# A change to a kernel

A Trainium2 kernel in raw Bass for eight cores. Each change is traced through the code before it is run; then its result is given, and at the end why.

## The inputs

From the reference program:

~~~python
kernel_name = 'mk_seq_preln_d1_jaxref_1024_8365d5'
def setup_inputs(seed: int = 0):
    np.random.seed(seed)
    _w = jnp.asarray
    def _L0_attn_setup():
        import jax, jax.numpy as jnp
        import numpy as np
        HEADS = 16
        DIMS = [64, 64, 64, 64]
        EPS = 0.0001
        P_POW = 2
        def _cdist(Q, K):
            q2 = jnp.sum(Q * Q, axis=-1)
            k2 = jnp.sum(K * K, axis=-1)
            qk = jnp.einsum('hbtd,hbsd->hbts', Q, K)
            d2 = q2[..., :, None] + k2[..., None, :] - 2.0 * qk
            return jnp.sqrt(jnp.maximum(d2, 0.0))
        key = jax.random.key(seed)
        ks = jax.random.split(key, 4)
        b, t, d_in = (2, 2048, 1024)
        d_proj = HEADS * sum(DIMS)
        X = jax.random.normal(ks[0], (b, t, d_in), dtype=jnp.float32)
        W_in = jax.random.normal(ks[1], (d_in, d_proj), dtype=jnp.float32) * d_in ** (-0.5)
        b_in = jnp.zeros((d_proj,), dtype=jnp.float32)
        W_out = jax.random.normal(ks[2], (HEADS * DIMS[2], d_in), dtype=jnp.float32) * (HEADS * DIMS[2]) ** (-0.5)
        b_out = jnp.zeros((d_in,), dtype=jnp.float32)
        return {'X': X, 'W_in': W_in, 'b_in': b_in, 'W_out': W_out, 'b_out': b_out}
    _L0_attn_in = _L0_attn_setup()
    def _L0_ffn_setup():
        import jax, jax.numpy as jnp
        import numpy as np
        key = jax.random.key(seed)
        kx, kw = jax.random.split(key)
        x = jax.random.normal(kx, (32, 4096, 1024), dtype=jnp.float32)
        weight = jax.random.normal(kw, (1024, 1024), dtype=jnp.float32) * 0.01
        return {'x': x, 'weight': weight}
    _L0_ffn_in = _L0_ffn_setup()
    _d = {
        "L0_attn_X": _L0_attn_in["X"],
        "L0_attn_W_in": _L0_attn_in["W_in"],
        "L0_attn_b_in": _L0_attn_in["b_in"],
        "L0_attn_W_out": _L0_attn_in["W_out"],
        "L0_attn_b_out": _L0_attn_in["b_out"],
        "L0_ffn_weight": _L0_ffn_in["weight"],
    }
    _x0 = _d["L0_attn_X"]
    _d["L0_attn_X"] = jax.random.normal(jax.random.fold_in(jax.random.key(seed), 1), (4, 4096, 1024), dtype=_x0.dtype)
    del _x0
    return _d
~~~

## The kernel

This version passes the check below. Lines that stand in the diff are not repeated here, as marked.

~~~python
import contextlib
import numpy as np
import concourse.bass as bass
import concourse.mybir as mybir
from concourse.bass_utils import run_bass_kernel_spmd
from concourse.alu_op_type import AluOpType as ALU
AF = mybir.ActivationFunctionType
F32 = mybir.dt.float32
BF16 = mybir.dt.bfloat16
B, T, D = 4, 4096, 1024
HEADS = 16
TOWN = 2048
SLEN = 4096
NPAIR = HEADS // 2
NCH = D // 128
NT = SLEN // 128
NTO = TOWN // 128
EPS = 1e-4
LNEPS = 1e-5
NU = HEADS * 64
UPP = 128
NACC = HEADS * 4
GPP = 24
# ... lines 24 to 30 stand in the diff
    h = u // 64
    return h, (u // 16) % 4, u % 16
# ... lines 33 to 41 stand in the diff
    identb_h = nc.dram_tensor("identb", [128, 128], BF16, kind="ExternalInput").ap()
    cst_h = nc.dram_tensor("cst", [128, 4], F32, kind="ExternalInput").ap()
    esum_h = nc.dram_tensor("esum", [128, 36], F32, kind="ExternalInput").ap()
    y_h = nc.dram_tensor("y", [TOWN, D], F32, kind="ExternalOutput").ap()
    base = nc.sbuf_base
    top = [((base + 63) // 64) * 64]
    def at(name, shape, dtype, offset):
        return nc.alloc_sbuf_tensor_at(name, shape, dtype, offset=offset)
    def place(nbytes):
        o = top[0]
        top[0] += nbytes
        return o
    o_xnt = place(65536)
    o_st = place(12288)
    o_w = place(8192)
    o_v = [place(2 * VROW), place(2 * VROW)]
    o_k = [place(8192), place(8192)]
    o_q = [place(4096), place(4096)]
    o_h = place(28672)
# ... lines 61 to 74 stand in the diff
    Hp = [at(f"Hp{i}", [128, TOWN], BF16, o_h + 4096 * i) for i in range(NPAIR - 1)]
    Hp.append(at("Hp7", [128, TOWN], BF16, o_xnt + 61440))
    yr = at("yr", [128, YB * 2048], F32, o_yr)
    wr = [at(f"wr{i}", [128, 1024], BF16, o_yr + 4096 * i) for i in range(2 * YB)]
# ... lines 79 to 86 stand in the diff
    nc.const_aps.register(F32, LNEPS, cst[:, 1:2])
    nc.const_aps.register(F32, EPS * EPS, cst[:, 2:3])
    xst = [at(f"xst{i}", [128, D], F32, o_yr + 4096 * i) for i in range(4)]
    xn = [at(f"xn{i}", [128, D], BF16, o_yr + 16384 + 2048 * i) for i in range(2)]
# ... lines 91 to 103 stand in the diff
    es = contextlib.ExitStack()
    pS = [es.enter_context(nc.psum_tensor(f"pS{i}", [128, 1024], F32)) for i in range(2)]
    pA = [es.enter_context(nc.psum_tensor(f"pA{i}", [128, 512], F32)) for i in range(2)]
    pp = es.enter_context(nc.psum_tensor("pp", [128, 1024], F32))
    ppb = [pp[:, 0:512], pp[:, 512:1024]]
    pT0 = [pS[0][:, 0:512].bitcast(BF16), pS[0][:, 512:1024].bitcast(BF16)]
    pT1 = [pA[0][:].bitcast(BF16), pA[1][:].bitcast(BF16)]
    def sem(name):
        return es.enter_context(nc.semaphore(name))
    s_cst = sem("cst_loaded")
    s_xld = [sem(f"x_loaded{i}") for i in range(4)]
    s_ms = sem("ones_set")
    s_bn = sem("bn")
    s_rstd = sem("rstd")
# ... lines 118 to 127 stand in the diff
    s_kq = [sem("kq0"), sem("kq1")]
    s_S = sem("scores")
    s_p1 = sem("p1")
    s_p2 = sem("p2")
    s_p3 = sem("p3")
    s_sq = sem("squares")
    s_av = sem("av")
    s_se = sem("rowinv")
    s_n = sem("normalised")
    s_h = sem("h_done")
# ... lines 138 to 144 stand in the diff
    s_o = sem("outproj")
    s_x1 = sem("x1")
    s_bn2 = sem("bn2")
    s_rstd2 = sem("rstd2")
    s_xn2 = sem("xn2")
    s_pt2 = sem("pt2")
    s_x2t = sem("x2t")
    s_f = sem("ffn")
    s_y = sem("y_done")
    s_out = sem("stored")
    def pro_group(t):
        n, i = t // 4 - 1, t % 4
        if n < 0:
            return None
        if n < 4:
            return "KVQG"[i], n
        return ("KV"[i], n) if i < 2 else None
    PRO = [pro_group(t) for t in range(NT + 2)]
    PRO_IDX = {}
# ... lines 164 to 169 stand in the diff
    def group_of(gi):
        if gi < 8:
            return "K", gi
        if gi < 12:
            return "Q", gi - 8
        if gi < 20:
            return "V", gi - 12
# ... lines 177 to 198 stand in the diff
                sync.wait_ge(s_hl, 2 * q + 2)
                for part in range(2):
                    c0 = part * 512
                    sync.dma_start(out=Kh[hp][64 + part:65 + part, :].rearrange("o (g n) -> o g n", n=512),
# ... lines 203 to 216 stand in the diff
            sync.dma_start(out=xt[t][:], in_=x_h[t * 128:(t + 1) * 128, :]).then_inc(s_xt[t], 16)
        sync.wait_ge(s_S, NU)
        sync.wait_ge(s_av, NU)
        sync.dma_start(out=boutb[:], in_=bout_h).then_inc(s_bo, 16)
        for t in range(7, NTO):
            sync.dma_start(out=xt[t][:], in_=x_h[t * 128:(t + 1) * 128, :]).then_inc(s_xt[t], 16)
        for t in range(NTO):
            sync.wait_ge(s_y, 2 * t + 2)
            sync.dma_start(out=y_h[t * 128:(t + 1) * 128, :], in_=xt[t][:]).then_inc(s_out, 16)
# ... lines 226 to 245 stand in the diff
        for t in range(NT + 2):
            if t < NT:
                tensor.wait_ge(s_xn, t + 1)
                if t >= 2:
# ... lines 250 to 275 stand in the diff
            if u % 64 == 0:
                tensor.wait_ge(s_kq[hp], 96 * (h // 2 + 1))
            if u >= 2:
                tensor.wait_ge(s_p2, u - 1)
            else:
                tensor.wait_ge(s_xnt, NT)
            for k in range(2):
                s = 2 * g + k
                i = tensor.matmul(pS[u % 2][:, k * 512:(k + 1) * 512],
                                  Kh[hp][:, s * 128:(s + 1) * 128],
# ... lines 286 to 327 stand in the diff
                tensor.wait_ge(s_hl, 2)
                tensor.wait_ge(s_ms, 6)
            v = Vs[(h // 2) % 2]
            for k in range(2):
                s = 2 * g + k
                i = tensor.matmul(pA[n % 2][:], v[:, s * 192 + 64 * hp:s * 192 + 64 * hp + 128],
                                  wr[u % (2 * YB)][:, k * 512:(k + 1) * 512],
                                  start=(s == 0), stop=(s == NT - 1))
            i.then_inc(s_av, 1)
        for u in range(NU + LAG):
            if u < NU:
                scores(u)
                if u // UPP + 1 < NPAIR:
                    splice(u // UPP + 1, u % UPP - B0)
            if u >= LAG:
                weighted_v(u - LAG)
        def out_proj(t):
            if t == 0:
                tensor.wait_ge(s_wo, 16)
                tensor.wait_ge(s_h, NACC)
                tensor.wait_ge(s_p2, NU)
            if t >= 2:
                tensor.wait_ge(s_x1, t - 1)
            for half in range(2):
                for p in range(NPAIR):
                    i = tensor.matmul(pS[t % 2][:, half * 512:(half + 1) * 512],
                                      Hp[p][:, t * 128:(t + 1) * 128],
                                      woutb[:, p * D + half * 512:p * D + (half + 1) * 512],
                                      start=(p == 0), stop=(p == NPAIR - 1))
# ... lines 357 to 369 stand in the diff
            if t == 0:
                tensor.wait_ge(s_sg, NCH)
            for half in range(2):
                if t >= 1:
                    tensor.wait_ge(s_y, 2 * t - 1 + half)
                for c in range(NCH):
                    i = tensor.matmul(ppb[half], xn2T[t % 2][:, c * 128:(c + 1) * 128],
                                      sgn[:, c * D + half * 512:c * D + (half + 1) * 512],
                                      start=(c == 0), stop=(c == NCH - 1))
                i.then_inc(s_f, 1)
        out_proj(0)
        out_proj(1)
        for t in range(NTO):
            transpose_x(t)
            if t + 2 < NTO:
                out_proj(t + 2)
            ffn(t)
    def vector_prog(vector):
        def norm(t):
            vector.wait_ge(s_rstd, t + 1)
            vector.wait_ge(s_bn, 3 * t + 3)
            if t >= 2:
# ... lines 392 to 417 stand in the diff
                vector.wait_ge(s_kq[0], 96 * q)
                vector.wait_ge(s_kq[1], 96 * q)
            vector.tensor_scalar(out=hl[:, 0:512], in0=src[0:24, :], scalar1=cst[0:24, 3:4], scalar2=None,
                                 op0=ALU.mult).then_inc(s_hl, 1)
            vector.wait_ge(s_hl, 2 * q + 1)
            vector.scalar_tensor_tensor(out=hl[:, 512:1024], in0=src[0:24, :], scalar=cst[0:24, 3:4],
                                        in1=hl[:, 0:512], op0=ALU.mult, op1=ALU.subtract).then_inc(s_hl, 1)
        for i in range(2):
# ... lines 426 to 434 stand in the diff
                    vector.bn_stats(out=bns[t % 2][:, 6 * half:6 * half + 6],
                                    in_=xst[t % 4][:, 512 * half:512 * (half + 1)]).then_inc(s_bn, 1)
                vector.wait_ge(s_bn, 3 * t + 2)
# ... lines 438 to 447 stand in the diff
            o = (u % (2 * YB)) * 1024
            vector.scalar_tensor_tensor(out=yr[:, o:o + 1024], in0=yr[:, o:o + 1024], scalar=0.5 / EPS,
                                        in1=pS[u % 2][:], op0=ALU.add, op1=ALU.mult).then_inc(s_p2, 1)
# ... lines 451 to 470 stand in the diff
            acc = pA[n % 2][a0:a0 + 64, :]
            if step == 0:
                vector.wait_ge(s_se, n + 1)
                vector.tensor_tensor(out=acc, in0=acc, in1=sE[a0:a0 + 64, :], op=ALU.mult).then_inc(s_n, 1)
            elif step == 1:
                vector.wait_ge(s_n, 2 * n + 1)
                vector.tensor_tensor(out=acc, in0=acc, in1=sE[a0:a0 + 64, :], op=ALU.mult).then_inc(s_n, 1)
# ... lines 478 to 484 stand in the diff
                second(u)
            if u < NU - UPP:
                splice(u // UPP + 1, u % UPP - B0)
            k = u - 18 - LAG
            if k >= 0 and k % 16 < 3 and k // 16 < NACC:
                normalise(k // 16, k % 16)
        def stats(t):
            vector.wait_ge(s_o, t + 1)
            vector.wait_ge(s_xb, t + 1)
            vector.tensor_tensor(out=xt[t][:], in0=pS[t % 2][:], in1=xt[t][:], op=ALU.add).then_inc(s_x1, 1)
            vector.wait_ge(s_x1, t + 1)
            for half in range(2):
                vector.bn_stats(out=bns2[t % 2][:, 6 * half:6 * half + 6],
                                in_=xt[t][:, 512 * half:512 * (half + 1)]).then_inc(s_bn2, 1)
            vector.wait_ge(s_bn2, 3 * t + 2)
            vector.bn_aggr(out=mv[t % 2][:], in_=bns2[t % 2][:]).then_inc(s_bn2, 1)
            vector.wait_ge(s_bn2, 3 * t + 3)
            vector.wait_ge(s_rstd2, t + 1)
            if t >= 2:
                vector.wait_ge(s_pt2, t - 1)
            vector.tensor_scalar(out=xn2[t % 2][:], in0=xt[t][:], scalar1=mv[t % 2][:, 0:1],
                                 scalar2=rs[t % 2][:], op0=ALU.subtract, op1=ALU.mult).then_inc(s_xn2, 1)
        def finish_tile(t):
            for half in range(2):
                vector.wait_ge(s_f, 2 * t + half + 1)
                vector.tensor_tensor(out=xt[t][:, half * 512:(half + 1) * 512], in0=ppb[half],
                                     in1=xt[t][:, half * 512:(half + 1) * 512], op=ALU.add).then_inc(s_y, 1)
        stats(0)
        for t in range(1, NTO):
            stats(t)
            finish_tile(t - 1)
        finish_tile(NTO - 1)
# ... lines 517 to 535 stand in the diff
                scalar.wait_ge(s_av, u - 2 * YB + 1)
            else:
                scalar.wait_ge(s_xn, NT)
                scalar.wait_ge(s_pt, NT)
            o = (u % (2 * YB)) * 1024
            scalar.activation(out=yr[:, o:o + 1024], in_=pS[u % 2][:],
                              func=AF.Abs_reciprocal_sqrt).then_inc(s_p1, 1)
        def third(u):
            scalar.wait_ge(s_p2, u + 1)
            o = (u % (2 * YB)) * 1024
            scalar.activation(out=yr[:, o:o + 1024], in_=yr[:, o:o + 1024], func=AF.Abs_reciprocal_sqrt,
                              bias=EPS * EPS, scale=2.0 * EPS).then_inc(s_p3, 1)
        def row_inverse(n):
            hp = (n // 4) % 2
            a0, r0 = 64 * hp, 64 * (1 - hp)
            prev = n - 1 if n % 4 else n - 5
            scalar.wait_ge(s_av, 16 * n + 16)
            if prev >= 0:
                scalar.wait_ge(s_n, 2 * prev + 2)
            scalar.activation(out=sE[a0:a0 + 64, :], in_=pA[n % 2][r0:r0 + 64, :], func=AF.Abs_reciprocal_sqrt,
                              bias=EPS).then_inc(s_se, 1)
        for u in range(NU + DRAIN):
            if u < NU:
                first(u)
            if 1 <= u <= NU:
                third(u - 1)
            if u >= 16 + LAG and (u - 16 - LAG) % 16 == 0 and (u - 16 - LAG) // 16 < NACC:
                row_inverse((u - 16 - LAG) // 16)
        scalar.wait_ge(s_wf, 16)
        scalar.wait_ge(s_av, NU)
        for c in range(NCH):
            scalar.activation(out=sgn[:, c * D:(c + 1) * D], in_=wffn[:, c * D:(c + 1) * D],
                              func=AF.Sign).then_inc(s_sg, 1)
        for t in range(NTO):
            scalar.wait_ge(s_bn2, 3 * t + 3)
            if t >= 2:
                scalar.wait_ge(s_xn2, t - 1)
            scalar.activation(out=rs[t % 2][:], in_=mv[t % 2][:, 1:2], func=AF.Abs_reciprocal_sqrt,
                              bias=LNEPS).then_inc(s_rstd2, 1)
            scalar.wait_ge(s_pt2, t + 1)
            if t >= 2:
# ... lines 577 to 602 stand in the diff
            gpsimd.tensor_tensor(out=wr[u % (2 * YB)][:], in0=yr[:, o:o + 1024], in1=yr[:, o:o + 1024],
                                 op=ALU.mult).then_inc(s_sq, 1)
        for u in range(NU + DRAIN):
            if SQD <= u < NU + SQD:
# ... lines 607 to 620 stand in the diff
            gpsimd.tensor_tensor(out=xt[t][:], in0=xt[t][:], in1=boutb[:], op=ALU.add).then_inc(s_xb, 1)
    with es:
        with nc.Block() as block:
            block.sync(sync_prog)
            block.tensor(tensor_prog)
            block.vector(vector_prog)
            block.scalar(scalar_prog)
            block.gpsimd(gpsimd_prog)
    return nc
_NC_CACHE = None
def kernel(L0_attn_X, L0_attn_W_in, L0_attn_b_in, L0_attn_W_out, L0_attn_b_out, L0_ffn_weight):
    global _NC_CACHE
    X = np.asarray(L0_attn_X, dtype=np.float32)
    W_in = np.asarray(L0_attn_W_in, dtype=np.float32)
    b_in = np.asarray(L0_attn_b_in, dtype=np.float32)
    W_out = np.asarray(L0_attn_W_out, dtype=np.float32)
# ... lines 637 to 647 stand in the diff
    identb = np.eye(128, dtype=np.float32).astype(ml_dtypes.bfloat16)
    cstv = np.zeros((128, 4), dtype=np.float32)
    cstv[:, 0] = EPS
    cstv[:, 1] = LNEPS
    cstv[:, 2] = EPS * EPS
    guard = 1.0 + 2.0 ** -16
    for hp in range(2):
        cstv[12 * hp:12 * hp + 8, 3] = guard
        cstv[12 * hp + 8:12 * hp + 12, 3] = 0.25 * guard
    esum = np.zeros((128, 36), dtype=np.float32)
    esum[0:64, 11] = 1.0
    esum[64:128, 23] = 1.0
    if _NC_CACHE is None:
        _NC_CACHE = build_nc()
    nc = _NC_CACHE
    in_maps = []
    for c in range(8):
# ... lines 665 to 671 stand in the diff
    out = np.empty((B, T, D), dtype=np.float32)
    for c in range(8):
        b, half = c // 2, c % 2
        out[b, half * TOWN:(half + 1) * TOWN, :] = res.results[c]["y"]
    return out
~~~

## The check

Each version is built for the chip and then run in the instruction-level simulator with its race detector on. The run must end, and the outputs must be finite and agree with the reference within bounds. A version can fail by a data race, a semaphore race, a deadlock, NaN or inf, wrong values, a read of memory that it has not written, or a refusal by the build. The simulator fills memory that was never written with NaN and refuses most reads of bytes that still belong to an earlier tile.

## Change 1, to the kernel above

~~~diff
--- before.py
+++ after.py
@@ -24,7 +24,7 @@
 YB = 5
 LAG = 7
 SQD = 2
-B0 = 12
+B0 = 3
 DRAIN = 48
 VROW = NT * 192
 def unit(u):
@@ -33,9 +33,9 @@
 def build_nc():
     nc = bass.Bass("TRN2", target_bir_lowering=False)
     x_h = nc.dram_tensor("x", [SLEN, D], F32, kind="ExternalInput").ap()
-    win_h = nc.dram_tensor("w_in", [NPAIR, 128, NCH * 512], F32, kind="ExternalInput").ap()
-    bqkg_h = nc.dram_tensor("b_qkg", [128, 3 * NPAIR], F32, kind="ExternalInput").ap()
-    bv_h = nc.dram_tensor("b_v", [NPAIR, 128, 128], F32, kind="ExternalInput").ap()
+    wkq_h = nc.dram_tensor("w_kq", [NPAIR, 128, NCH * 256], F32, kind="ExternalInput").ap()
+    wvg_h = nc.dram_tensor("w_vg", [NPAIR, 128, NCH * 256], F32, kind="ExternalInput").ap()
+    bias_h = nc.dram_tensor("b_kqvg", [128, 4 * NPAIR], F32, kind="ExternalInput").ap()
     wout_h = nc.dram_tensor("w_out", [128, NCH * D], F32, kind="ExternalInput").ap()
     bout_h = nc.dram_tensor("b_out", [128, D], F32, kind="ExternalInput").ap()
     wffn_h = nc.dram_tensor("w_ffn", [128, NCH * D], F32, kind="ExternalInput").ap()
@@ -61,14 +61,17 @@
     o_yr = place(YB * 8192)
     o_sq = place(4096)
     o_se = place(2048)
-    o_bv = place(512)
-    o_bqkg = place(96)
+    o_vt = place(1024)
+    o_bias = place(128)
+    o_bq2 = place(32)
+    o_ident = place(256)
     o_cst = place(32)
     o_esum = place(160)
     o_lns = place(128)
     XnT = at("XnT", [128, NCH * SLEN], BF16, o_xnt)
     st = at("st", [128, SLEN + TOWN], BF16, o_st)
-    Wp = at("Wp", [128, NCH * 512], BF16, o_w)
+    Wkq = at("Wkq", [128, NCH * 256], BF16, o_w)
+    Wvg = at("Wvg", [128, NCH * 256], BF16, o_w + 4096)
     Vs = [at(f"Vs{i}", [128, VROW], BF16, o_v[i]) for i in range(2)]
     Kh = [at(f"Kh{i}", [68, SLEN], BF16, o_k[i]) for i in range(2)]
     Qh = [at(f"Qh{i}", [68, TOWN], BF16, o_q[i]) for i in range(2)]
@@ -79,8 +82,10 @@
     sq = at("sq", [128, 1024], F32, o_sq)
     hl = at("hl", [24, 1024], BF16, o_sq)
     sE = at("sE", [128, 512], F32, o_se)
-    bv = at("bv", [128, 128], F32, o_bv)
-    bqkg = at("bqkg", [128, 3 * NPAIR], F32, o_bqkg)
+    vt = at("vt", [128, 512], BF16, o_vt)
+    bias = at("bias", [128, 4 * NPAIR], F32, o_bias)
+    bq2 = at("bq2", [128, 1], F32, o_bq2)
+    ident = at("ident", [128, 128], BF16, o_ident)
     cst = at("cst", [128, 4], F32, o_cst)
     esum = at("esum", [128, 36], F32, o_esum)
     nc.const_aps.register(F32, EPS, cst[:, 0:1])
@@ -91,13 +96,11 @@
     bns = [at(f"bns{i}", [128, 12], F32, o_yr + 20480 + 64 * i) for i in range(2)]
     mv = [at(f"mv{i}", [128, 2], F32, o_lns + 32 * i) for i in range(2)]
     rs = [at(f"rs{i}", [128, 1], F32, o_lns + 64 + 32 * i) for i in range(2)]
-    ident0 = at("ident0", [128, 128], BF16, o_yr + 24576)
     woutb = at("woutb", [128, NCH * D], BF16, o_xnt)
     wffn = at("wffn", [128, NCH * D], F32, o_xnt + 16384)
     sgn = at("sgn", [128, NCH * D], BF16, o_yr + 16384)
     xt = [at(f"xt{i}", [128, D], F32, o_st + 4096 * i) for i in range(NTO)]
     boutb = at("boutb", [128, D], F32, o_yr + 12288)
-    ident1 = at("ident1", [128, 128], BF16, o_sq)
     xn2 = [at(f"xn2{i}", [128, D], BF16, o_yr + 2048 * i) for i in range(2)]
     xn2T = [at(f"xn2T{i}", [128, D], BF16, o_yr + 4096 + 2048 * i) for i in range(2)]
     bns2 = [at(f"bns2{i}", [128, 12], F32, o_yr + 8192 + 64 * i) for i in range(2)]
@@ -118,10 +121,16 @@
     s_xn = sem("xn")
     s_pt = sem("pt")
     s_xnt = sem("xnt")
-    s_w = sem("w_loaded")
-    s_bv = sem("bv_loaded")
+    s_wkq = sem("wkq_loaded")
+    s_wvg = sem("wvg_loaded")
     s_pp = sem("proj_done")
+    s_e0 = sem("first_pair_evac")
+    s_v0 = sem("first_pair_v")
     s_ppf = sem("proj_evac")
+    s_vt = sem("v_transposed")
+    s_v = sem("v_ready")
+    s_kc = sem("k_copied")
+    s_bq = sem("bq2")
     s_ksq = sem("k_squared")
     s_ksum = sem("k_summed")
     s_hl = sem("hl")
@@ -138,7 +147,6 @@
     s_wo = sem("wout_loaded")
     s_wf = sem("wffn_loaded")
     s_bo = sem("bout_loaded")
-    s_id = sem("ident_loaded")
     s_xt = [sem(f"xt_loaded{i}") for i in range(NTO)]
     s_xb = sem("xb")
     s_sg = sem("sgn")
@@ -164,6 +172,8 @@
     for g in PRO:
         if g is not None:
             PRO_IDX[g] = len(PRO_IDX)
+    PRO_ORDER = [g for g in PRO if g is not None]
+    PRO_V = [g for g in PRO if g is not None and g[0] == "V"]
     PRO_SUMS = [g for g in PRO if g is not None and g[0] in "KQ"]
     def row_of(kind, n):
         return n if kind == "K" else 8 + n
@@ -177,22 +187,22 @@
         return "G", gi - 20
     def sync_prog(sync):
         sync.dma_start(out=cst[:], in_=cst_h).then_inc(s_cst, 16)
-        sync.dma_start(out=ident0[:], in_=identb_h).then_inc(s_cst, 16)
+        sync.dma_start(out=ident[:], in_=identb_h).then_inc(s_cst, 16)
         for t in range(NT):
             if t >= 4:
                 sync.wait_ge(s_xn, t - 3)
             sync.dma_start(out=xst[t % 4][:], in_=x_h[t * 128:(t + 1) * 128, :]).then_inc(s_xld[t % 4], 16)
             if t == 3:
-                sync.dma_start(out=bqkg[:], in_=bqkg_h).then_inc(s_cst, 16)
+                sync.dma_start(out=bias[:], in_=bias_h).then_inc(s_cst, 16)
                 sync.dma_start(out=esum[:], in_=esum_h).then_inc(s_cst, 16)
-                sync.dma_start(out=bv[:], in_=bv_h[0]).then_inc(s_bv, 16)
         for q in range(NPAIR):
             for hp in range(2):
                 a0 = 64 * hp
-                sync.wait_ge(s_ppf, GPP if q == 0 else GPP * q + 12)
                 if q >= 1:
+                    sync.wait_ge(s_ppf, GPP * (q - 1) + 12)
                     sync.wait_ge(s_S, UPP * (q - 1) + 64 * (hp + 1))
                 else:
+                    sync.wait_ge(s_e0, GPP)
                     sync.wait_ge(s_ms, 6)
                 sync.dma_start(out=Kh[hp][0:64, :], in_=st[a0:a0 + 64, 0:SLEN]).then_inc(s_kq[hp], 16)
                 sync.dma_start(out=Qh[hp][0:64, :], in_=st[a0:a0 + 64, SLEN:SLEN + TOWN]).then_inc(s_kq[hp], 16)
@@ -203,14 +213,10 @@
                                    in_=hl[12 * hp:12 * hp + 8, c0:c0 + 512]).then_inc(s_kq[hp], 16)
                     sync.dma_start(out=Qh[hp][66 + part:67 + part, :].rearrange("o (g n) -> o g n", n=512),
                                    in_=hl[12 * hp + 8:12 * hp + 12, c0:c0 + 512]).then_inc(s_kq[hp], 16)
-            if q + 1 < NPAIR:
-                sync.wait_ge(s_ppf, GPP * (q + 1))
-                sync.dma_start(out=bv[:], in_=bv_h[q + 1]).then_inc(s_bv, 16)
-        sync.wait_ge(s_ppf, GPP * NPAIR)
+        sync.wait_ge(s_ppf, GPP * (NPAIR - 1))
         sync.dma_start(out=wffn[:], in_=wffn_h).then_inc(s_wf, 16)
         sync.wait_ge(s_kq[0], 96 * NPAIR)
         sync.wait_ge(s_kq[1], 96 * NPAIR)
-        sync.dma_start(out=ident1[:], in_=identb_h).then_inc(s_id, 16)
         for t in range(7):
             if t == 5:
                 sync.wait_ge(s_av, UPP * (NPAIR - 1))
@@ -226,20 +232,16 @@
         sync.wait_ge(s_out, 16 * NTO)
     def tensor_prog(tensor):
         def project(kind, n, dst, c):
-            j0 = {"K": 0, "Q": 128, "G": 256}[kind]
-            return tensor.matmul(dst, Wp[:, c * 512 + j0:c * 512 + j0 + 128],
-                                 XnT[:, c * SLEN + n * 512:c * SLEN + (n + 1) * 512],
+            w = Wkq if kind in "KQ" else Wvg
+            j0 = c * 256 + (0 if kind in "KV" else 128)
+            return tensor.matmul(dst, w[:, j0:j0 + 128], XnT[:, c * SLEN + n * 512:c * SLEN + (n + 1) * 512],
                                  start=(c == 0), stop=(c == NCH - 1))
-        def project_v(t, dst):
-            k = t % 4
-            for c in range(NCH):
-                i = tensor.matmul(dst[:, k * 128:(k + 1) * 128],
-                                  XnT[:, c * SLEN + t * 128:c * SLEN + (t + 1) * 128],
-                                  Wp[:, c * 512 + 384:c * 512 + 512],
-                                  start=(c == 0), stop=(c == NCH - 1))
-            return i
-        def rowsum(dst, q, m, row):
-            tensor.wait_ge(s_ksq, m + 1 if q == 0 else 12 + 6 * (q - 1) + m // 2 + 1)
+        def turn_v(dst):
+            for k in range(4):
+                i = tensor.transpose(dst.bitcast(BF16)[:, k * 128:(k + 1) * 128],
+                                     vt[:, k * 128:(k + 1) * 128], ident[:])
+            i.then_inc(s_vt, 1)
+        def rowsum(dst, m, row):
             tensor.matmul(dst[0:24, :], esum[:, 11 - row:35 - row], sq[:, (m % 2) * 512:(m % 2) * 512 + 512],
                           start=(m == 0), stop=(m == 11)).then_inc(s_ksum, 1)
         tensor.wait_ge(s_cst, 64)
@@ -250,26 +252,31 @@
                     tensor.wait_ge(s_xnt, t - 1)
                 for c in range(NCH):
                     i = tensor.transpose(pT0[t % 2][:, c * 128:(c + 1) * 128],
-                                         xn[t % 2][:, c * 128:(c + 1) * 128], ident0[:])
+                                         xn[t % 2][:, c * 128:(c + 1) * 128], ident[:])
                 i.then_inc(s_pt, 1)
             if PRO[t] is not None:
                 kind, n = PRO[t]
                 k = PRO_IDX[PRO[t]]
-                tensor.wait_ge(s_w, 16)
+                tensor.wait_ge(s_wkq, 16)
+                tensor.wait_ge(s_wvg, 16)
                 tensor.wait_ge(s_xnt, 4 * n + 4)
                 if k >= 2:
-                    tensor.wait_ge(s_ppf, k - 1)
-                if kind == "V":
-                    for tt in range(4 * n, 4 * n + 4):
-                        i = project_v(tt, ppb[k % 2])
-                else:
-                    for c in range(NCH):
-                        i = project(kind, n, ppb[k % 2], c)
+                    tensor.wait_ge(s_e0, k - 1)
+                if k >= 2 and PRO_ORDER[k - 2] in PRO_V:
+                    tensor.wait_ge(s_v0, PRO_V.index(PRO_ORDER[k - 2]) + 1)
+                for c in range(NCH):
+                    i = project(kind, n, ppb[k % 2], c)
                 i.then_inc(s_pp, 1)
+            if t >= 1 and PRO[t - 1] in PRO_V:
+                k = PRO_IDX[PRO[t - 1]]
+                tensor.wait_ge(s_e0, k + 1)
+                turn_v(ppb[k % 2])
             if t >= 4 and PRO[t - 4] in PRO_SUMS:
                 m = PRO_SUMS.index(PRO[t - 4])
-                rowsum(pA[0], 0, m, row_of(*PRO[t - 4]))
-        rowsum(pA[0], 0, 11, row_of(*PRO_SUMS[11]))
+                tensor.wait_ge(s_ksq, m + 1)
+                rowsum(pA[0], m, row_of(*PRO[t - 4]))
+        tensor.wait_ge(s_ksq, 12)
+        rowsum(pA[0], 11, row_of(*PRO_SUMS[11]))
         def scores(u):
             h, qc, g = unit(u)
             hp = h % 2
@@ -286,42 +293,64 @@
                                   Qh[hp][:, qc * 512:(qc + 1) * 512], start=True, stop=True)
             i.then_inc(s_S, 1)
         def splice(q, j):
+            g0 = GPP * (q - 1)
             if 0 <= j < 48:
                 gi, quarter = j // 4, j % 4
                 kind, n = group_of(gi)
                 if quarter == 0:
                     if gi == 0:
-                        tensor.wait_ge(s_w, 16 * (q + 1))
+                        tensor.wait_ge(s_wkq, 16 * (q + 1))
                         tensor.wait_ge(s_hl, 2 * q)
-                    tensor.wait_ge(s_ppf, GPP * q + max(0, gi - 1))
+                    if q >= 2 or gi >= 2:
+                        tensor.wait_ge(s_ppf, g0 + max(0, gi - 1))
+                    else:
+                        tensor.wait_ge(s_v0, 8)
                 for c in range(2 * quarter, 2 * quarter + 2):
                     i = project(kind, n, ppb[gi % 2], c)
                 if quarter == 3:
                     i.then_inc(s_pp, 1)
-            if 48 <= j < 84 and j % 6 < 2:
-                m = 2 * ((j - 48) // 6) + j % 6
+            if 49 <= j < 73 and j % 2 == 1:
+                m = (j - 49) // 2
                 if m == 0:
-                    tensor.wait_ge(s_ppf, GPP * q + 11)
-                rowsum(ppb[0], q, m, m)
-            if 49 <= j < 109:
-                gi, quarter = 12 + (j - 49) // 5, (j - 49) % 5
+                    tensor.wait_ge(s_ppf, g0 + 12)
+                else:
+                    tensor.wait_ge(s_ksq, 12 * q + m)
+                tensor.matmul(ppb[1], ident[:], st[:, m * 512:(m + 1) * 512],
+                              start=True, stop=True).then_inc(s_kc, 1)
+            if 52 <= j < 76 and j % 2 == 0:
+                m = (j - 52) // 2
+                tensor.wait_ge(s_ksq, 12 * q + m + 1)
+                rowsum(ppb[0], m, m)
+            if 76 <= j < 124:
+                gi, quarter = 12 + (j - 76) // 4, j % 4
                 kind, n = group_of(gi)
+                bank = ppb[(gi + 1) % 2]
                 if quarter == 0:
-                    tensor.wait_ge(s_ppf, GPP * q + gi)
-                if quarter < 4:
-                    if kind == "V":
-                        i = project_v(4 * n + quarter, ppb[1])
+                    if gi == 12:
+                        tensor.wait_ge(s_wvg, 16 * (q + 1))
+                        tensor.wait_ge(s_ksq, 12 * q + 12)
+                    elif gi == 13:
+                        tensor.wait_ge(s_hl, 2 * q + 2)
+                    elif gi < 22:
+                        tensor.wait_ge(s_v, 8 * (q - 1) + gi - 13)
                     else:
-                        for c in range(2 * quarter, 2 * quarter + 2):
-                            i = project(kind, n, ppb[1], c)
-                    if quarter == 3:
-                        i.then_inc(s_pp, 1)
+                        tensor.wait_ge(s_ppf, g0 + gi - 1)
+                for c in range(2 * quarter, 2 * quarter + 2):
+                    i = project(kind, n, bank, c)
+                if quarter == 3:
+                    i.then_inc(s_pp, 1)
+            if 81 <= j <= 109 and (j - 81) % 4 == 0:
+                n = (j - 81) // 4
+                tensor.wait_ge(s_ppf, g0 + 13 + n)
+                turn_v(ppb[(n + 1) % 2])
         def weighted_v(u):
             h, qc, g = unit(u)
             hp, n = h % 2, u // 16
             tensor.wait_ge(s_sq, u + 1)
-            if u % 128 == 0:
-                tensor.wait_ge(s_ppf, GPP * (h // 2 + 1))
+            if u == 0:
+                tensor.wait_ge(s_v0, 8)
+            elif u % UPP == 0:
+                tensor.wait_ge(s_v, 8 * (h // 2))
             if g == 0 and n >= 2:
                 tensor.wait_ge(s_h, n - 1)
             if u == 0:
@@ -357,13 +386,11 @@
             i.then_inc(s_o, 1)
         def transpose_x(t):
             tensor.wait_ge(s_xn2, t + 1)
-            if t == 0:
-                tensor.wait_ge(s_id, 16)
             if t >= 2:
                 tensor.wait_ge(s_x2t, t - 1)
             for c in range(NCH):
                 i = tensor.transpose(pT1[t % 2][:, c * 128:(c + 1) * 128],
-                                     xn2[t % 2][:, c * 128:(c + 1) * 128], ident1[:])
+                                     xn2[t % 2][:, c * 128:(c + 1) * 128], ident[:])
             i.then_inc(s_pt2, 1)
         def ffn(t):
             tensor.wait_ge(s_x2t, t + 1)
@@ -392,26 +419,32 @@
                 vector.wait_ge(s_pt, t - 1)
             vector.tensor_scalar(out=xn[t % 2][:], in0=xst[t % 4][:], scalar1=mv[t % 2][:, 0:1],
                                  scalar2=rs[t % 2][:], op0=ALU.subtract, op1=ALU.mult).then_inc(s_xn, 1)
-        def evac(q, k, kind, n, src):
-            vector.wait_ge(s_pp, k + 1)
-            if kind == "K":
-                vector.tensor_scalar(out=st[:, n * 512:(n + 1) * 512], in0=src,
-                                     scalar1=bqkg[:, 3 * q:3 * q + 1], scalar2=None,
+        def evac(q, gi, src):
+            kind, n = group_of(gi)
+            b0 = 4 * q + "KQVG".index(kind)
+            dst = {"K": st[:, n * 512:(n + 1) * 512], "Q": st[:, SLEN + (n % 4) * 512:SLEN + (n % 4 + 1) * 512],
+                   "V": vt[:], "G": Hp[q][:, (n % 4) * 512:(n % 4 + 1) * 512]}[kind]
+            vector.wait_ge(s_pp, GPP * q + gi + 1)
+            if kind == "Q":
+                vector.tensor_scalar(out=dst, in0=src, scalar1=bias[:, b0:b0 + 1], scalar2=-2.0,
+                                     op0=ALU.add, op1=ALU.mult).then_inc(s_ppf, 1)
+            else:
+                vector.tensor_scalar(out=dst, in0=src, scalar1=bias[:, b0:b0 + 1], scalar2=None,
                                      op0=ALU.add).then_inc(s_ppf, 1)
-            elif kind == "Q":
-                vector.tensor_scalar(out=st[:, SLEN + n * 512:SLEN + (n + 1) * 512], in0=src,
-                                     scalar1=bqkg[:, 3 * q + 1:3 * q + 2], scalar2=-2.0,
-                                     op0=ALU.add, op1=ALU.mult).then_inc(s_ppf, 1)
-            elif kind == "G":
-                vector.tensor_scalar(out=Hp[q][:, n * 512:(n + 1) * 512], in0=src,
-                                     scalar1=bqkg[:, 3 * q + 2:3 * q + 3], scalar2=None,
-                                     op0=ALU.add).then_inc(s_ppf, 1)
-            else:
-                vector.tensor_tensor(
-                    out=Vs[q % 2][:, n * 768:(n + 1) * 768].rearrange("p (t k e) -> p t k e", k=3, e=64)[:, :, 0:3:2, :],
-                    in0=src.rearrange("p (t k e) -> p t k e", k=2, e=64),
-                    in1=bv[:].rearrange("p (k e) -> p k e", k=2).unsqueeze(1).broadcast_to([128, 4, 2, 64]),
-                    op=ALU.add).then_inc(s_ppf, 1)
+        def place_v(q, n, src):
+            vector.wait_ge(s_vt, 8 * q + n + 1)
+            vector.tensor_copy(
+                out=Vs[q % 2][:, n * 768:(n + 1) * 768].rearrange("p (t k e) -> p t k e", k=3, e=64)[:, :, 0:3:2, :],
+                in_=src.bitcast(BF16)[:, 0:512].rearrange("p (t k e) -> p t k e", k=2, e=64)).then_inc(s_v, 1)
+        def k_square(q, m):
+            vector.wait_ge(s_kc, 12 * (q - 1) + m + 1)
+            if m == 0:
+                vector.wait_ge(s_kq[0], 96 * q)
+                vector.wait_ge(s_kq[1], 96 * q)
+            elif m >= 2:
+                vector.wait_ge(s_ksum, 12 * q + m - 1)
+            vector.tensor_tensor(out=sq[:, (m % 2) * 512:(m % 2) * 512 + 512], in0=ppb[1],
+                                 in1=st[:, m * 512:(m + 1) * 512], op=ALU.mult).then_inc(s_ksq, 1)
         def hi_lo(q, src):
             vector.wait_ge(s_ksum, 12 * (q + 1))
             if q >= 1:
@@ -426,9 +459,7 @@
             vector.memset(Vs[i][:].rearrange("p (t c) -> p t c", c=192)[:, :, 64:128], 1.0).then_inc(s_ms, 1)
             vector.memset(Kh[i][64:68, :], 1.0).then_inc(s_ms, 1)
             vector.memset(Qh[i][64:68, :], 1.0).then_inc(s_ms, 1)
-        vector.wait_ge(s_cst, 64)
-        vector.wait_ge(s_bv, 16)
-        for t in range(NT + 5):
+        for t in range(NT + 1):
             if t < NT:
                 vector.wait_ge(s_xld[t % 4], 16 * (t // 4 + 1))
                 for half in range(2):
@@ -438,10 +469,10 @@
                 vector.bn_aggr(out=mv[t % 2][:], in_=bns[t % 2][:]).then_inc(s_bn, 1)
             if 1 <= t <= NT:
                 norm(t - 1)
-            if 3 <= t and t - 3 < NT + 2 and PRO[t - 3] is not None:
-                kind, n = PRO[t - 3]
-                k = PRO_IDX[PRO[t - 3]]
-                evac(0, k, kind, n, ppb[k % 2])
+            if t == 3:
+                vector.wait_ge(s_cst, 64)
+                vector.tensor_scalar(out=bq2[:], in0=bias[:, 1:2], scalar1=-2.0, scalar2=None,
+                                     op0=ALU.mult).then_inc(s_bq, 1)
         hi_lo(0, pA[0])
         def second(u):
             vector.wait_ge(s_p1, u + 1)
@@ -451,20 +482,24 @@
         def splice(q, j):
             if 4 <= j <= 48 and j % 4 == 0:
                 gi = j // 4 - 1
-                kind, n = group_of(gi)
                 if gi == 0:
                     vector.wait_ge(s_kq[0], 96 * q)
                     vector.wait_ge(s_kq[1], 96 * q)
-                evac(q, GPP * q + gi, kind, n, ppb[gi % 2])
-            if 53 <= j <= 108 and (j - 53) % 5 == 0:
-                gi = 12 + (j - 53) // 5
-                kind, n = group_of(gi)
-                if gi == 12:
-                    vector.wait_ge(s_bv, 16 * (q + 1))
+                evac(q, gi, ppb[gi % 2])
+            if 50 <= j < 74 and j % 2 == 0:
+                k_square(q, (j - 50) // 2)
+            if j == 75:
+                hi_lo(q, ppb[0])
+            if 80 <= j <= 124 and j % 4 == 0:
+                gi = 12 + (j - 80) // 4
+                if 12 < gi < 20:
+                    vector.wait_ge(s_vt, 8 * q + gi - 12)
+                evac(q, gi, ppb[(gi + 1) % 2])
+            if 82 <= j <= 110 and (j - 82) % 4 == 0:
+                n = (j - 82) // 4
+                if n == 0:
                     vector.wait_ge(s_av, UPP * (q - 1))
-                evac(q, GPP * q + gi, kind, n, ppb[1])
-            if j == 85:
-                hi_lo(q, ppb[0])
+                place_v(q, n, ppb[(n + 1) % 2])
         def normalise(n, step):
             h, qc = n // 4, n % 4
             a0 = 64 * (h % 2)
@@ -478,7 +513,7 @@
             else:
                 gated = Hp[h // 2][a0:a0 + 64, qc * 512:(qc + 1) * 512]
                 vector.wait_ge(s_n, 2 * n + 2)
-                vector.wait_ge(s_ppf, GPP * (h // 2 + 1))
+                vector.wait_ge(s_e0, GPP) if h < 2 else vector.wait_ge(s_ppf, GPP * (h // 2))
                 vector.tensor_tensor(out=gated, in0=acc, in1=gated, op=ALU.mult).then_inc(s_h, 1)
         for u in range(NU + DRAIN):
             if u < NU:
@@ -517,19 +552,49 @@
     def scalar_prog(scalar):
         scalar.preload_act_table(AF.Abs_reciprocal_sqrt)
         scalar.wait_ge(s_cst, 64)
-        for t in range(NT + 2):
+        def evac(g):
+            kind, n = g
+            k = PRO_IDX[g]
+            src = ppb[k % 2]
+            scalar.wait_ge(s_pp, k + 1)
+            if kind == "K":
+                scalar.activation(out=st[:, n * 512:(n + 1) * 512], in_=src, func=AF.Identity,
+                                  bias=bias[:, 0:1]).then_inc(s_e0, 1)
+            elif kind == "Q":
+                scalar.wait_ge(s_bq, 1)
+                scalar.activation(out=st[:, SLEN + n * 512:SLEN + (n + 1) * 512], in_=src, func=AF.Identity,
+                                  bias=bq2[:], scale=-2.0).then_inc(s_e0, 1)
+            elif kind == "G":
+                scalar.activation(out=Hp[0][:, n * 512:(n + 1) * 512], in_=src, func=AF.Identity,
+                                  bias=bias[:, 3:4]).then_inc(s_e0, 1)
+            else:
+                if n >= 1:
+                    scalar.wait_ge(s_vt, n)
+                scalar.activation(out=vt[:], in_=src, func=AF.Identity, bias=bias[:, 2:3]).then_inc(s_e0, 1)
+        def place_v(g):
+            n = g[1]
+            scalar.wait_ge(s_vt, n + 1)
+            scalar.activation(
+                out=Vs[0][:, n * 768:(n + 1) * 768].rearrange("p (t k e) -> p t k e", k=3, e=64)[:, :, 0:3:2, :],
+                in_=ppb[PRO_IDX[g] % 2].bitcast(BF16)[:, 0:512].rearrange("p (t k e) -> p t k e", k=2, e=64),
+                func=AF.Copy).then_inc(s_v0, 1)
+        for t in range(NT + 5):
             if t < NT:
                 scalar.wait_ge(s_bn, 3 * t + 3)
                 if t >= 2:
                     scalar.wait_ge(s_xn, t - 1)
                 scalar.activation(out=rs[t % 2][:], in_=mv[t % 2][:, 1:2], func=AF.Abs_reciprocal_sqrt,
                                   bias=LNEPS).then_inc(s_rstd, 1)
-            if t >= 2:
+            if 2 <= t < NT + 2:
                 k = t - 2
                 scalar.wait_ge(s_pt, k + 1)
                 scalar.activation(out=XnT[:].rearrange("p (c s) -> p c s", s=SLEN)[:, :, k * 128:(k + 1) * 128],
                                   in_=pT0[k % 2].rearrange("p (c s) -> p c s", s=128),
                                   func=AF.Copy).then_inc(s_xnt, 1)
+            if 2 <= t < NT + 4 and PRO[t - 2] is not None:
+                evac(PRO[t - 2])
+            if t >= 3 and PRO[t - 3] in PRO_V:
+                place_v(PRO[t - 3])
         def first(u):
             scalar.wait_ge(s_S, u + 1)
             if u >= 2 * YB:
@@ -577,26 +642,18 @@
                 scalar.wait_ge(s_f, 2 * t - 2)
             scalar.activation(out=xn2T[t % 2][:], in_=pT1[t % 2], func=AF.Copy).then_inc(s_x2t, 1)
     def gpsimd_prog(gpsimd):
-        gpsimd.dma_start(out=Wp[:], in_=win_h[0]).then_inc(s_w, 16)
+        gpsimd.dma_start(out=Wkq[:], in_=wkq_h[0]).then_inc(s_wkq, 16)
+        gpsimd.dma_start(out=Wvg[:], in_=wvg_h[0]).then_inc(s_wvg, 16)
         for m, g in enumerate(PRO_SUMS):
             c0 = (0 if g[0] == "K" else SLEN) + g[1] * 512
-            gpsimd.wait_ge(s_ppf, PRO_IDX[g] + 1)
+            gpsimd.wait_ge(s_e0, PRO_IDX[g] + 1)
             if m >= 2:
                 gpsimd.wait_ge(s_ksum, m - 1)
             gpsimd.tensor_tensor(out=sq[:, (m % 2) * 512:(m % 2) * 512 + 512], in0=st[:, c0:c0 + 512],
                                  in1=st[:, c0:c0 + 512], op=ALU.mult).then_inc(s_ksq, 1)
-        gpsimd.wait_ge(s_ppf, GPP)
-        gpsimd.dma_start(out=Wp[:], in_=win_h[1]).then_inc(s_w, 16)
-        def k_square(q, i):
-            c0 = i * 1024
-            gpsimd.wait_ge(s_ppf, GPP * q + 2 * i + 2)
-            if i == 0:
-                gpsimd.wait_ge(s_kq[0], 96 * q)
-                gpsimd.wait_ge(s_kq[1], 96 * q)
-            else:
-                gpsimd.wait_ge(s_ksum, 12 * q + 2 * i)
-            gpsimd.tensor_tensor(out=sq[:], in0=st[:, c0:c0 + 1024], in1=st[:, c0:c0 + 1024],
-                                 op=ALU.mult).then_inc(s_ksq, 1)
+        gpsimd.wait_ge(s_e0, GPP)
+        gpsimd.dma_start(out=Wkq[:], in_=wkq_h[1]).then_inc(s_wkq, 16)
+        gpsimd.dma_start(out=Wvg[:], in_=wvg_h[1]).then_inc(s_wvg, 16)
         def square(u):
             gpsimd.wait_ge(s_p3, u + 1)
             o = (u % (2 * YB)) * 1024
@@ -607,14 +664,16 @@
                 square(u - SQD)
             if u < NU - UPP:
                 q, j = u // UPP + 1, u % UPP - B0
-                if 44 <= j < 80 and (j - 44) % 6 == 0:
-                    k_square(q, (j - 44) // 6)
-                if j == 112:
-                    gpsimd.wait_ge(s_ppf, GPP * (q + 1))
-                    if q + 1 < NPAIR:
-                        gpsimd.dma_start(out=Wp[:], in_=win_h[q + 1]).then_inc(s_w, 16)
-                    else:
-                        gpsimd.dma_start(out=woutb[:], in_=wout_h).then_inc(s_wo, 16)
+                if j == 52 and q + 1 < NPAIR:
+                    gpsimd.wait_ge(s_ppf, GPP * (q - 1) + 12)
+                    gpsimd.dma_start(out=Wkq[:], in_=wkq_h[q + 1]).then_inc(s_wkq, 16)
+            if u >= UPP and u % UPP == 2:
+                q = u // UPP
+                gpsimd.wait_ge(s_ppf, GPP * q)
+                if q + 1 < NPAIR:
+                    gpsimd.dma_start(out=Wvg[:], in_=wvg_h[q + 1]).then_inc(s_wvg, 16)
+                else:
+                    gpsimd.dma_start(out=woutb[:], in_=wout_h).then_inc(s_wo, 16)
         gpsimd.wait_ge(s_bo, 16)
         for t in range(NTO):
             gpsimd.wait_ge(s_xt[t], 16)
@@ -637,11 +696,11 @@
     b_out = np.asarray(L0_attn_b_out, dtype=np.float32)
     W_ffn = np.asarray(L0_ffn_weight, dtype=np.float32)
     import ml_dtypes
-    win = W_in.reshape(NCH, 128, NPAIR, 2, 4, 64)[:, :, :, :, [1, 0, 3, 2], :]
-    win = np.ascontiguousarray(win.transpose(2, 1, 0, 4, 3, 5)).reshape(NPAIR, 128, NCH * 512)
+    wp = W_in.reshape(NCH, 128, NPAIR, 2, 4, 64).transpose(2, 1, 0, 4, 3, 5)
+    wkq = np.ascontiguousarray(wp[:, :, :, [1, 0]]).reshape(NPAIR, 128, NCH * 256)
+    wvg = np.ascontiguousarray(wp[:, :, :, [2, 3]]).reshape(NPAIR, 128, NCH * 256)
     bp = b_in.reshape(NPAIR, 2, 4, 64)
-    bqkg = np.ascontiguousarray(bp[:, :, [1, 0, 3], :].transpose(1, 3, 0, 2)).reshape(128, 3 * NPAIR)
-    bvb = np.ascontiguousarray(np.broadcast_to(bp[:, :, 2, :].reshape(NPAIR, 1, 128), (NPAIR, 128, 128)))
+    bkqvg = np.ascontiguousarray(bp[:, :, [1, 0, 2, 3], :].transpose(1, 3, 0, 2)).reshape(128, 4 * NPAIR)
     wout = np.ascontiguousarray(W_out.reshape(NCH, 128, D).transpose(1, 0, 2)).reshape(128, NCH * D)
     wffn = np.ascontiguousarray(W_ffn.T.reshape(NCH, 128, D).transpose(1, 0, 2)).reshape(128, NCH * D)
     boutb = np.ascontiguousarray(np.broadcast_to(b_out.reshape(1, D), (128, D)))
@@ -665,7 +724,7 @@
         b, half = c // 2, c % 2
         xb = X[b] if half == 0 else np.roll(X[b], -TOWN, axis=0)
         in_maps.append({
-            "x": np.ascontiguousarray(xb), "w_in": win, "b_qkg": bqkg, "b_v": bvb, "w_out": wout,
+            "x": np.ascontiguousarray(xb), "w_kq": wkq, "w_vg": wvg, "b_kqvg": bkqvg, "w_out": wout,
             "b_out": boutb, "w_ffn": wffn, "identb": identb, "cst": cstv, "esum": esum,
         })
     res = run_bass_kernel_spmd(nc, in_maps, core_ids=list(range(8)))
~~~

### Trace

1. The diff in order.
   - `B0` goes from 12 to 3.
   - Inputs become `w_kq`, `w_vg` and `b_kqvg`, and the host repacks to match.
   - SBUF gains `vt`, `bias`, `bq2` and a permanent `ident`. `Wp` splits into `Wkq` and `Wvg` within the same 8192 bytes.
   - New semaphores are `s_wkq`, `s_wvg`, `s_e0`, `s_v0`, `s_vt`, `s_v`, `s_kc` and `s_bq`. `s_w`, `s_bv` and `s_id` go.
   - The sync queue loses its `bv` loads and has its `s_ppf` counts shifted by one pair.
   - On the tensor queue, `project_v` is replaced by a transposed projection plus `turn_v`. The splice timetable and the prologue loop are rewritten.
   - On the vector queue, the first pair's evacuations go away; `place_v`, `k_square` and `bq2` arrive.
   - The scalar queue takes the first pair's evacuations and V placement, over `range(NT + 5)`.
   - The gpsimd queue loses its spliced K squares and issues the two weight loads separately.

2. Weight layout. `wp` has axes (pair, 128, chunk, kind, head, 64). `[1, 0]` gives K then Q, and `[2, 3]` gives V then G. `project` uses `j0 = c * 256 + (0 if kind in "KV" else 128)`, which picks K/V at 0 and Q/G at 128. The bias columns `[1, 0, 2, 3]` are K, Q, V, G, and `4 * q + "KQVG".index(kind)` agrees. The scalar path uses columns 0, 2 and 3, with `bq2` as -2 times column 1, so `scale=-2.0` with that bias gives -2(x + b). The layout closes.

3. Load counts. `s_cst` receives `cst`, `ident`, `bias` and `esum`, which is 4 × 16 = 64. The vector writes `bq2` at t == 3 after waiting for 64, and Q evacuation waits `s_bq`. Both new buffers are written before their first read.

4. Prologue timetable. With NT = 32, `PRO` has 34 entries, indices 0 to 33. `pro_group(t)` takes n = t // 4 - 1.
   - Indices 4 to 19 hold K, V, Q, G for n = 0 to 3.
   - After that only i = 0 and 1 carry groups: K4 at 20, V4 at 21, K5 at 24, V5 at 25, K6 at 28, V6 at 29, K7 at 32, V7 at 33.
   - The total is 16 + 8 = 24 groups, which equals GPP. `PRO_V` has 8 members.

5. First trips, asked as: does the tensor queue block the scalar queue?
   - t = 4 projects K0 into bank 0, and t = 5 projects V0 into bank 1.
   - At t = 6 Q0 goes into bank 0 after `s_e0` >= 1. The scalar supplies that at its t = 6, needing `s_pp` 1 and `s_pt` 5, both earlier.
   - Then `PRO[5]` is V0, so the tensor waits `s_e0` >= 2 and runs `turn_v(ppb[1])`. The scalar's t = 7 evacuates V0, needing `s_bn` 24, `s_xn` 6, `s_pt` 6 and `s_pp` 2, none of which lies behind the tensor's wait.
   - `s_vt` becomes 1.
   - At t = 7 G0 needs `s_e0` 2 and, since `PRO_ORDER[1]` is V0, `s_v0` 1. The scalar's t = 8 first evacuates Q0 (`s_pp` 3, already given) and then `place_v` with `s_vt` 1.

   No cycle here, and bank 1 is not reused before its transpose has been read out.

6. Middle trip: `vt` reuse. V1 is at index 9. The scalar writes `vt` for n = 1 after `scalar.wait_ge(s_vt, n)`, that is 1, so the first transposes have read it. The increment sits on the last of four transposes. The Trainium skill's TensorE page says matmuls start and complete in program order, so one increment on the last covers all four.

7. Last trips of the tensor loop, `for t in range(NT + 2)`, so t ends at 33.
   - t = 30: `PRO[29]` is V6, so `turn_v` runs. It is the seventh, and `s_vt` is 7.
   - t = 32: K7 is projected. `PRO[31]` is None, so no turn. `PRO[28]` is K6, so its row sum runs (m = 10).
   - t = 33: V7 is projected and increments `s_pp` to 24. The turn test looks at `PRO[32]`, which is K7, so no turn.
   - The loop ends. Turning V7 would need t = 34.

8. Does anything after the loop turn V7? The hunk prints the code without a gap. After the loop stand `tensor.wait_ge(s_ksq, 12)` and `rowsum(pA[0], 11, row_of(*PRO_SUMS[11]))`, then `def scores(u)`. The tail handles the K7 row sum, which likewise falls past the loop, but contains no `turn_v`. `s_vt` therefore stands at 7 when the prologue is finished.

9. Who needs the eighth? The scalar loop runs t to 36. Its evacuation guard `2 <= t < NT + 4` reaches t = 35 with `PRO[33]`, so V7 is evacuated into `vt` (n = 7, waits `s_vt` >= 7, met). At t = 36, `PRO[33] in PRO_V` calls `place_v`, with n = 7: `scalar.wait_ge(s_vt, n + 1)`, meaning 8. This stands in the scalar program before `first(0)`.

10. Can a later `turn_v` supply the eighth count? The other caller is `splice`, at j = 81 for n = 0, with `splice(u // UPP + 1, u % UPP - B0)`. That is u = 84. `scores(2)` waits `s_p2` >= 1. The vector's `second(0)` gives it only after `s_p1` >= 1, which comes from scalar `first(0)`, behind the stuck wait. The tensor issues `scores(0)` and `scores(1)`, whose splice offsets are negative, and stops at u = 2. A second stop waits at u = 3, where j = 0: its `s_v0` >= 8 cannot be met either, since `s_v0` is 7.

11. The remaining engines. The vector finishes `hi_lo(0, pA[0])` once `s_ksum` is 12, then waits on `s_p1`. Gpsimd loads the second pair's weights after `s_e0` 24 and waits on `s_p3`. Sync copies pair 0 and then waits for pair-1 counts. No engine outside this ring raises `s_vt`.

12. Earlier faults that could come first. Prologue projection banks are guarded by `s_e0` and `s_v0`. `sq` halves are guarded by `s_ksum` m - 1. `hl` overwrites `sq` only after `s_ksum` 12. The new `ident` no longer shares bytes with `yr` or `sq`. The transposes write bf16 from bf16 inputs at unit step in even runs, the form the skill's PSUM page describes as landing in place. V placement reads bf16 from PSUM, which ScalarE may do. Nothing printed fails before the stuck wait.

13. Forecast. The missing eighth turn does not depend on timing: seven increments meet a wait for eight on every schedule. Expected result: the prologue completes apart from V7's placement, then scalar, tensor and vector wait on each other for ever. Any hazard in the later splice timetable lies beyond that point.

Verdict before the run: it deadlocks (chance of passing: 3 in 100).

### Result

The version deadlocked.

~~~text
DeadlockException: Deadlock detected!
simulate(): machine quiescent with 5 timeline(s) still parked — deadlock:
  Core 0: DVE waits for ACT, ACT waits for PE, PE waits for DVE.
  Core 0: DVE is stuck at I-10475 (EventSemaphore, just before kernel.py:480): p1 (Sem127) is 0 and must be >= 1. ACT I-14277 (Activation, kernel.py:606) would add 1, but comes 5 instructions after I-14272, where ACT is stuck; 1023 more instructions would add to it.
  Core 0: ACT is stuck at I-14272 (EventSemaphore, just before kernel.py:577): v_transposed (Sem117) is 7 and must be >= 8. PE I-1731 (Matmult, kernel.py:241) would add 1, but comes 664 instructions after I-1067, where PE is stuck; 55 more instructions would add to it.
  Core 0: PE is stuck at I-1067 (EventSemaphore, just before kernel.py:291): p2 (Sem128) is 0 and must be >= 1. DVE I-10476 (TensorScalarPtr, kernel.py:480) would add 1, but comes 1 instruction after I-10475, where DVE is stuck; 1023 more instructions would add to it.
  Core 0: SP is stuck at I-204 (EventSemaphore, just before kernel.py:207): proj_evac (Sem116) is 0 and must be >= 12. DVE I-10494 (TensorScalarPtr, kernel.py:432) would add 1, but comes 19 instructions after I-10475, where DVE is stuck; 167 more instructions would add to it.
  Core 0: PL is stuck at I-19737 (EventSemaphore, just before kernel.py:660): p3 (Sem129) is 0 and must be >= 1. ACT I-14283 (Activation, kernel.py:611) would add 1, but comes 11 instructions after I-14272, where ACT is stuck; 1023 more instructions would add to it.
~~~

## Trying a fix

Steps 7 to 9 found it: `v_transposed` is 7, ACT needs 8 for V7; DVE lacks `p1`, PE `p2`. Turn V7 after the loop. Likewise gpsimd's unbounded `u % UPP == 2` fires at u = 1026, awaiting 192 `s_ppf` counts of 168; bound it.

~~~diff
--- before.py
+++ after.py
@@ -278,4 +278,6 @@
         tensor.wait_ge(s_ksq, 12)
         rowsum(pA[0], 11, row_of(*PRO_SUMS[11]))
+        tensor.wait_ge(s_e0, GPP)
+        turn_v(ppb[PRO_IDX[PRO_V[7]] % 2])
         def scores(u):
             h, qc, g = unit(u)
@@ -668,5 +670,5 @@
                     gpsimd.wait_ge(s_ppf, GPP * (q - 1) + 12)
                     gpsimd.dma_start(out=Wkq[:], in_=wkq_h[q + 1]).then_inc(s_wkq, 16)
-            if u >= UPP and u % UPP == 2:
+            if UPP <= u < NU and u % UPP == 2:
                 q = u // UPP
                 gpsimd.wait_ge(s_ppf, GPP * q)
~~~

`s_e0` reaches 24 once V7 is in `vt`, which needs only seven turns, so the eighth turn runs and ACT places V7 from bank 1. Gpsimd now stops its weight loads at u = 898, leaving `s_wo` at 16. The spliced counts for `s_ppf`, `s_kc`, `s_ksq`, `s_vt` and `s_v` close on recount. The risk is a race or wrong value in the spliced part, which the failed run never reached. Chance of passing: 88 in 100.

The patched version passed the check.

The patched version passed in the simulator (not run on a chip), which confirms the missing turn; the `UPP <= u < NU` hunk was not run alone, so it rests on the count. The patch cures the fault and keeps the change. The added `tensor.wait_ge(s_e0, GPP)` puts no new condition on `scores(0)`: that call already waits for `s_kq[0]` to reach 96, and sync issues the first pair's copies only after its own `sync.wait_ge(s_e0, GPP)`. The turn could also stand before the wait for `s_ksq` 12.

## Why change 1 failed

The rule comes from the code: a wait for at least a count needs that many increments that do not themselves stand behind the wait, and no wait may exceed the total its semaphore reaches.

Before the change neither could go wrong here. `project_v` computed V with tokens already on the partitions, so no turn followed the last projection. The gpsimd load at `j == 112` stood under `if u < NU - UPP`, so it ended with the splices. The new load at `u % UPP == 2` stands outside that guard, in a loop that runs to `NU + DRAIN`, and reaches q = 8 at u = 1026, where the splices serve pairs 1 to 7.

A chip would hang too: the count cannot arrive on any schedule.

The trace in hindsight. The forecast was right, and steps 7 to 10 decided it. The message also gives 1 + 55 = 56 later turns, which is 7 pairs of 8, and confirms step 11's stops for sync and gpsimd.

The trace did not follow the gpsimd loop past NU, so the second hang went unseen; the patched version does not have that wait. Its passing run settles step 13's doubt about the later timetable for the simulator.

To carry over. When a pipelined loop is split over engines with offsets such as `PRO[t - 1]` and `PRO[t - 3]`, compute for each engine the last index its range serves and compare the counts. Run loops that extend past the work (`NU + DRAIN`) to their last trip, checking each wait against the total its semaphore can reach.
